# Layer 1: the final layer norm's sum of squares (ScalarE) and reciprocal root (GpSimd) move one pipeline step later, with a separate scratch output

A Trainium2 kernel in raw Bass, reviewed for correctness before it was run.

## The reference

~~~python
import numpy as np
import jax
import jax.numpy as jnp
def _softmax(x, axis=-1):
    return jax.nn.softmax(x, axis=axis)
def _gelu(x):
    return jax.nn.gelu(x, approximate=True)
def _silu(x):
    return jax.nn.silu(x)
def _sigmoid(x):
    return jax.nn.sigmoid(x)
def _layernorm(x, axis=-1, eps=1e-05):
    m = jnp.mean(x, axis=axis, keepdims=True)
    v = jnp.var(x, axis=axis, keepdims=True)
    return (x - m) / jnp.sqrt(v + eps)
def _scatter_add(tgt, idx, src, axis=0):
    return tgt.at[idx].add(src)
def _segment_sum(src, seg, n):
    return jax.ops.segment_sum(src, seg, n)
kernel_name = 'mk_adj_resnorm_d2_adj_r2_d7da6c'
def setup_inputs(seed: int=0):
    np.random.seed(seed)
    _w = jnp.asarray
    def _rec_inputs():
        import jax
        import jax.numpy as jnp
        _gk = jax.random.key(seed)
        x = -0.0001538 + 1 * jax.random.normal(jax.random.fold_in(_gk, 1), (128, 64, 384), jnp.float32)
        _a = jax.random.bernoulli(jax.random.fold_in(_gk, 2), 0.0625, (128, 64, 64))
        _a = jnp.logical_or(_a, jnp.swapaxes(_a, -1, -2))
        _a = jnp.logical_or(_a, jnp.eye(64, dtype=bool))
        _af = _a.astype(jnp.float32)
        _af = _af * jax.random.uniform(jax.random.fold_in(_gk, 3), (128, 64, 64), jnp.float32, 0.05, 5.06092)
        adj = _af
        return (x, adj)
    x, adj = _rec_inputs()
    def _L0_gnn_setup():
        import jax, jax.numpy as jnp
        import numpy as np
        D_MODEL = 384
        NHEADS = 8
        D_FF = 1536
        B, N = (8, 512)
        EPS = 1e-06
        def _rmsnorm(x, alpha, gamma):
            x = x * jax.lax.rsqrt(jnp.mean(x * x, axis=-1, keepdims=True) + EPS)
            return alpha * x + gamma
        key = jax.random.key(seed)
        ks = jax.random.split(key, 10)
        d, f = (D_MODEL, D_FF)
        s = 1.0 / np.sqrt(d)
        inp = {'x': jax.random.normal(ks[0], (B, N, d), dtype=jnp.float32), 'attn_bias': jax.random.normal(ks[1], (B, N, N), dtype=jnp.float32), 'wq': jax.random.normal(ks[2], (d, d), dtype=jnp.float32) * s, 'bq': jnp.zeros((d,), jnp.float32), 'wk': jax.random.normal(ks[3], (d, d), dtype=jnp.float32) * s, 'bk': jnp.zeros((d,), jnp.float32), 'wv': jax.random.normal(ks[4], (d, d), dtype=jnp.float32) * s, 'bv': jnp.zeros((d,), jnp.float32), 'wo': jax.random.normal(ks[5], (d, d), dtype=jnp.float32) * s, 'bo': jnp.zeros((d,), jnp.float32), 'w1': jax.random.normal(ks[6], (d, f), dtype=jnp.float32) * s, 'b1': jnp.zeros((f,), jnp.float32), 'w2': jax.random.normal(ks[7], (f, d), dtype=jnp.float32) * (1.0 / np.sqrt(f)), 'b2': jnp.zeros((d,), jnp.float32), 'alpha1': jnp.ones((d,), jnp.float32), 'gamma1': jnp.ones((d,), jnp.float32), 'alpha2': jnp.ones((d,), jnp.float32), 'gamma2': jnp.ones((d,), jnp.float32)}
        return inp
    _L0_gnn_all = _L0_gnn_setup()
    _L0_gnn_in = {k: v for k, v in _L0_gnn_all.items() if k in ('wq', 'bq', 'wk', 'bk', 'wv', 'bv', 'wo', 'bo', 'w1', 'b1', 'w2', 'b2', 'alpha1', 'gamma1', 'alpha2', 'gamma2')}
    del _L0_gnn_all
    def _L1_gnn_setup():
        import jax, jax.numpy as jnp
        import numpy as np
        NUM_HEADS = 12
        HIDDEN = 384
        HEAD = HIDDEN // NUM_HEADS
        B, N = (16, 256)
        key = jax.random.key(seed)
        ks = jax.random.split(key, 9)
        s = 0.02
        return {'x': jax.random.normal(ks[0], (B, N, HIDDEN), jnp.float32), 'spatial_encoding': jax.random.normal(ks[1], (B, N, N), jnp.float32), 'edge_encoding': jax.random.normal(ks[2], (B, N, N), jnp.float32), 'Wq': jax.random.normal(ks[3], (HIDDEN, HIDDEN), jnp.float32) * s, 'Wk': jax.random.normal(ks[4], (HIDDEN, HIDDEN), jnp.float32) * s, 'Wv': jax.random.normal(ks[5], (HIDDEN, HIDDEN), jnp.float32) * s, 'bv': jax.random.normal(ks[6], (HIDDEN,), jnp.float32) * s, 'Wo': jax.random.normal(ks[7], (HIDDEN, HIDDEN), jnp.float32) * s, 'bo': jax.random.normal(ks[8], (HIDDEN,), jnp.float32) * s}
    _L1_gnn_all = _L1_gnn_setup()
    _L1_gnn_in = {k: v for k, v in _L1_gnn_all.items() if k in ('Wq', 'Wk', 'Wv', 'bv', 'Wo', 'bo')}
    del _L1_gnn_all
    return {'x': x, 'adj': adj, 'L0_gnn_wq': _L0_gnn_in['wq'], 'L0_gnn_bq': _L0_gnn_in['bq'], 'L0_gnn_wk': _L0_gnn_in['wk'], 'L0_gnn_bk': _L0_gnn_in['bk'], 'L0_gnn_wv': _L0_gnn_in['wv'], 'L0_gnn_bv': _L0_gnn_in['bv'], 'L0_gnn_wo': _L0_gnn_in['wo'], 'L0_gnn_bo': _L0_gnn_in['bo'], 'L0_gnn_w1': _L0_gnn_in['w1'], 'L0_gnn_b1': _L0_gnn_in['b1'], 'L0_gnn_w2': _L0_gnn_in['w2'], 'L0_gnn_b2': _L0_gnn_in['b2'], 'L0_gnn_alpha1': _L0_gnn_in['alpha1'], 'L0_gnn_gamma1': _L0_gnn_in['gamma1'], 'L0_gnn_alpha2': _L0_gnn_in['alpha2'], 'L0_gnn_gamma2': _L0_gnn_in['gamma2'], 'L1_gnn_Wq': _L1_gnn_in['Wq'], 'L1_gnn_Wk': _L1_gnn_in['Wk'], 'L1_gnn_Wv': _L1_gnn_in['Wv'], 'L1_gnn_bv': _L1_gnn_in['bv'], 'L1_gnn_Wo': _L1_gnn_in['Wo'], 'L1_gnn_bo': _L1_gnn_in['bo']}
def reference(x, adj, L0_gnn_wq, L0_gnn_bq, L0_gnn_wk, L0_gnn_bk, L0_gnn_wv, L0_gnn_bv, L0_gnn_wo, L0_gnn_bo, L0_gnn_w1, L0_gnn_b1, L0_gnn_w2, L0_gnn_b2, L0_gnn_alpha1, L0_gnn_gamma1, L0_gnn_alpha2, L0_gnn_gamma2, L1_gnn_Wq, L1_gnn_Wk, L1_gnn_Wv, L1_gnn_bv, L1_gnn_Wo, L1_gnn_bo):
    import jax
    import jax.numpy as jnp
    def _L0_gnn_ref(x, attn_bias, wq, bq, wk, bk, wv, bv, wo, bo, w1, b1, w2, b2, alpha1, gamma1, alpha2, gamma2):
        import jax, jax.numpy as jnp
        import numpy as np
        D_MODEL = 384
        NHEADS = 8
        D_FF = 1536
        B, N = (8, 512)
        EPS = 1e-06
        def _rmsnorm(x, alpha, gamma):
            x = x * jax.lax.rsqrt(jnp.mean(x * x, axis=-1, keepdims=True) + EPS)
            return alpha * x + gamma
        b, n, d = x.shape
        h = NHEADS
        dh = d // h
        scaling = dh ** (-0.5)
        def split_heads(t):
            return t.reshape(b, n, h, dh).transpose(0, 2, 1, 3)
        q = split_heads(x @ wq + bq)
        k = split_heads(x @ wk + bk)
        v = split_heads(x @ wv + bv)
        scores = jnp.einsum('bhqd,bhkd->bhqk', q, k) * scaling
        scores = scores + attn_bias[:, None, :, :]
        attn = jax.nn.softmax(scores, axis=-1)
        ctx = jnp.einsum('bhij,bhjd->bhid', attn, v)
        ctx = ctx.transpose(0, 2, 1, 3).reshape(b, n, d)
        attn_out = ctx @ wo + bo
        x = _rmsnorm(x + attn_out, alpha1, gamma1)
        ff = jax.nn.silu(x @ w1 + b1) @ w2 + b2
        x = _rmsnorm(x + ff, alpha2, gamma2)
        return x
    def _L1_gnn_ref(x, spatial_encoding, edge_encoding, Wq, Wk, Wv, bv, Wo, bo):
        import jax, jax.numpy as jnp
        import numpy as np
        NUM_HEADS = 12
        HIDDEN = 384
        HEAD = HIDDEN // NUM_HEADS
        B, N = (16, 256)
        b, n, h = x.shape
        scale = jnp.asarray(HIDDEN, x.dtype) ** (-0.5)
        q = (x @ Wq.T).reshape(b, n, NUM_HEADS, HEAD)
        k = (x @ Wk.T).reshape(b, n, NUM_HEADS, HEAD)
        v = (x @ Wv.T + bv).reshape(b, n, NUM_HEADS, HEAD)
        bias = (spatial_encoding + edge_encoding)[:, None]
        scores = jnp.einsum('bqhd,bkhd->bhqk', q, k) * scale + bias
        row_nonzero = jnp.any(scores != 0, axis=-1, keepdims=True)
        scores = jnp.where(row_nonzero, scores, -jnp.inf)
        p = jax.nn.softmax(scores, axis=-1)
        p = jnp.nan_to_num(p)
        out = jnp.einsum('bhqk,bkhd->bqhd', p, v).reshape(b, n, h)
        return out @ Wo.T + bo
    x = _layernorm(x + _L0_gnn_ref(x, adj, L0_gnn_wq, L0_gnn_bq, L0_gnn_wk, L0_gnn_bk, L0_gnn_wv, L0_gnn_bv, L0_gnn_wo, L0_gnn_bo, L0_gnn_w1, L0_gnn_b1, L0_gnn_w2, L0_gnn_b2, L0_gnn_alpha1, L0_gnn_gamma1, L0_gnn_alpha2, L0_gnn_gamma2), axis=-1)
    x = _layernorm(x + _L1_gnn_ref(x, adj, adj, L1_gnn_Wq, L1_gnn_Wk, L1_gnn_Wv, L1_gnn_bv, L1_gnn_Wo, L1_gnn_bo), axis=-1)
    return x
_drawn_inputs = setup_inputs
def setup_inputs(seed=0):
    import zlib
    import numpy as np
    out = dict(_drawn_inputs(seed))
    spreads = {'L0_gnn_bq': (0.0, 0.642),
     'L0_gnn_bk': (0.0, 0.8),
     'L0_gnn_bv': (0.0, 0.1),
     'L0_gnn_bo': (0.0, 0.1),
     'L0_gnn_b1': (0.0, 0.335),
     'L0_gnn_b2': (0.0, 0.1),
     'L0_gnn_alpha1': (1.0, 0.2),
     'L0_gnn_gamma1': (1.0, 0.2),
     'L0_gnn_alpha2': (1.0, 0.2),
     'L0_gnn_gamma2': (1.0, 0.2)}
    factors = {'L1_gnn_Wq': 8.0, 'L1_gnn_Wk': 8.0, 'L1_gnn_bv': 6.316, 'L1_gnn_bo': 3.0}
    for name, (base, spread) in spreads.items():
        noise = np.random.default_rng([zlib.crc32(name.encode()), seed]).standard_normal(out[name].shape)
        drawn = base * np.exp(spread * noise) if base else spread * noise
        out[name] = jnp.asarray(drawn.astype(out[name].dtype))
    for name, factor in factors.items():
        out[name] = (out[name] * factor).astype(out[name].dtype)
    return out
~~~

## The kernel before

This version passed the check below.

Parts that the change does not touch are left out, as marked.

~~~python
from contextlib import ExitStack
import concourse.bass as bass
from concourse import mybir
F32 = mybir.dt.float32
F32R = mybir.dt.float32r
ALU = mybir.AluOpType
ACT = mybir.ActivationFunctionType
AX_X = mybir.AxisListType.X
P = 128
GRAPHS, NODES, D = 128, 64, 384
TOKENS = GRAPHS * NODES
TILES = 2
GROUP = TILES * P
GB = GROUP // NODES
NG = TOKENS // GROUP
KT = D // P
H0, H1 = 8, 12
DH0, DH1 = D // H0, D // H1
F = 1536
FC = F // P
FP = FC // 2
RING = 3
EPS_RMS, EPS_LN = 1e-6, 1e-5
ROOT = float(D) ** -0.5
# ... lines 25 to 39 left out
def layer0(nc, block, sem, x, xT, adj, w, w_next, x2, shared):
    VW = DH0 + 1
    VE = H0 // 2 * VW
    with ExitStack() as ctx:
        def sb(name, shape, dt=F32):
            return ctx.enter_context(nc.sbuf_tensor(name, shape, dt))
        bank = [ctx.enter_context(nc.psum_tensor(f"a_bank{i}", [P, 512], F32)) for i in range(8)]
        A, B, ACC = bank[0:3], bank[3:6], bank[6:8]
        wide = {"wq": D, "wk": D, "wv": 2 * VE, "wo": D, "w1": F, "w2": D}
        tall = {n: FC if n == "w2" else KT for n in wide}
        W = {n: [sb(f"a_{n}_{s}", [P, tall[n], wide[n]], F32R) for s in ("hi", "lo")] for n in ("w1", "w2")}
# ... lines 51 to 69 left out
        STAGE_AT = sum(n for name, n in sizes[:[name for name, _ in sizes].index("q")])
        xt_raw = v["xt_raw"]
        x_bo, x_res, ctxt, x1, x1_b2, z = (
            v[n].rearrange("p (t d) -> p t d", t=TILES) for n in ("x_bo", "x_res", "ctx", "x1", "x1_b2", "z"))
        q = v["q"].rearrange("p (k n) -> p k n", k=KT)
# ... lines 75 to 89 left out
        rstd1, rstd2, rstd3 = (sb(f"a_rstd{i}", [P, TILES]) for i in (1, 2, 3))
        zsum, nmean, nmean_c = (sb(f"a_{n}", [P, TILES]) for n in ("zsum", "nmean", "nmean_c"))
        bias_loaded, const_loaded, row_set = sem("bias_loaded"), sem("const_loaded"), sem("row_set")
        xt_loaded, x_loaded, res_loaded, adj_loaded, x2_stored = (
# ... lines 94 to 111 left out
        SLOT = KT * 2 * shared["VE1"]
# ... lines 113 to 148 left out
        N_BIAS = 5 + 2
        N_CONST = 3 + len(rows) - 1 + 2
        last = {}
        @block.sync
        def _(sp):
# ... lines 154 to 209 left out
            def load_third():
                sp.wait_ge(third_set, 1)
                for i, piece in enumerate(third):
                    load_piece(sp, piece, third_loaded[i], DH1)
            def step(g, att=True, ffn=True, late=True, more=True):
                if att:
                    if more:
                        load_xt(g + 1)
                    if not ffn:
# ... lines 219 to 223 left out
                    if not ffn:
# ... lines 225 to 227 left out
                        load_parts("w2", range(4, FC))
                    if more:
                        load_adj(g + 1)
                elif ffn:
                    load_third()
                if late:
                    store(g - 2)
                if ffn:
                    load_res(g - 1)
                if att and more:
                    load_x(g + 1)
            step(0, ffn=False, late=False)
            step(1, late=False)
            with sp.Fori(2, NG - 1) as g:
                step(g)
            step(NG - 1, more=False)
            step(NG, att=False)
            last["sync"] = lambda: store(NG - 1)
        @block.tensor
        def _(pe):
# ... lines 248 to 280 left out
            def scores(g, t, ffn):
# ... lines 282 to 289 left out
                for k in range(KT):
                    b0, b1_, h = SPAN0[k]
                    for s in range(2):
                        n = TILES * t + s
                        r = pe.matmul(out[64 * s:64 * s + 64, h * NODES:(h + b1_ - b0) * NODES],
                                      q[:, k, n * NODES:(n + 1) * NODES],
                                      k_blocks[:, n, b0:b1_, :].rearrange("p b n -> p (b n)"),
                                      start=k == 0, stop=k == KT - 1, skip_group_check=True)
                r.then_inc(s_mm, 1)
            def turn_p(g, t):
# ... lines 300 to 307 left out
            def pv(g, t):
# ... lines 309 to 314 left out
                for h in range(H0 // 2):
                    for s in range(2):
                        n = TILES * t + s
                        vv = v_pairs[:, n, :].rearrange("p (r h c) -> p h r c", r=2, h=H0 // 2)[:, h]
                        r = pe.matmul(out[64 * s:64 * s + 64, h * 2 * VW:(h + 1) * 2 * VW].rearrange("p (r c) -> p r c", r=2),
                                      pt[:, t, h * P + 64 * s:h * P + 64 * s + 64], vv, start=True, stop=True,
                                      skip_group_check=True)
                r.then_inc(pv_mm, 1)
            def turn_ctx(g, t):
# ... lines 324 to 326 left out
                for k in range(KT):
                    r = pe.transpose(B[1 + t][:, k * P:(k + 1) * P], ctxt[:, t, k * P:(k + 1) * P], ident[:])
                r.then_inc(ct_mm, 1)
            def attn_out(g, t):
# ... lines 331 to 360 left out
            def ffn2(f, p):
# ... lines 362 to 372 left out
                r.then_inc(f2_mm, 1)
            def step(g, att=True, ffn=True, more=True):
                f = g - 1
                if att and not (isinstance(g, int) and g == 1):
# ... lines 377 to 420 left out
            with pe.Fori(2, NG - 1) as g:
                step(g)
            step(NG - 1, more=False)
            step(NG, att=False)
        @block.scalar
        def _(act):
# ... lines 427 to 437 left out
            def take_q(g):
                wait(act, s_mm, TILES * g)
                act.wait_ge(qk_mm, 3 * g + 1)
                for m in range(2):
                    r = act.activation(q[:, m, :], A[0][:, m * GROUP:(m + 1) * GROUP], ACT.Identity, bias=bq[:, m:m + 1])
                r.then_inc(q_done, 1)
                act.wait_ge(qk_mm, 3 * g + 2)
                act.activation(q[:, 2, :], A[1][:, 0:GROUP], ACT.Identity, bias=bq[:, 2:3])
                for b in range(*SPAN0[0][:2]):
                    r = act.activation(k_blocks[:, :, b, :], A[1][:, GROUP:2 * GROUP].rearrange("p (g n) -> p g n", g=GB),
                                       ACT.Identity, bias=kbias[:, b:b + 1], scale=mask[:, b:b + 1])
                r.then_inc(q_done, 1)
            def keep_v(g, t):
# ... lines 451 to 459 left out
            def hidden(f, p):
# ... lines 461 to 464 left out
                for s in range(2):
                    m = 2 * p + s
                    r = act.activation(silu[:, p % 2, s * GROUP:(s + 1) * GROUP], A[p % 3][:, s * GROUP:(s + 1) * GROUP],
                                       ACT.Silu, bias=b1[:, m:m + 1])
                r.then_inc(silu_done, 1)
                act.wait_ge(silu_done, FP * f + p + 1)
# ... lines 471 to 479 left out
            def ctxt_high(g, t):
                act.wait_ge(ct_mm, TILES * g + t + 1)
                wait(act, o_mm, TILES * (g - 1) + t + 1)
                act.activation(ctx_t[0][:, t, :], B[1 + t][:, 0:D], ACT.Copy).then_inc(ctxt_hi, 1)
            def square(src, done, out, result, n, t, junk, bias=0.0):
                act.wait_ge(done, n)
                act.activation(junk, src[:, t, :], ACT.Square, bias=bias, scale=ROOT, accum_out=out[:, t:t + 1]).then_inc(result, 1)
            def mean_square(f):
                for t in range(TILES):
                    square(z, y2_done, ssq2, sq2_done, TILES * f + t + 1, t, silu[:, t, 0:D])
            def variance(e):
                for t in range(TILES):
                    square(z, mean_done, ssq3, sq3_done, 2 * (e + 1), t, ctxt[:, t, :], bias=nmean_c[:, t:t + 1])
            high(first[0], first_loaded[0], w_hi)
            split_x(0)
# ... lines 495 to 497 left out
            act.wait_ge(kbias_set, 1)
            def step(g, att=True, ffn=True, late=True, more=True):
                f, e = g - 1, g - 2
                fresh = att and not ffn
# ... lines 502 to 506 left out
                if ffn and isinstance(f, int) and f == 0:
                    part_high("w2", range(8, FC))
                if late:
                    variance(e)
                if ffn:
# ... lines 512 to 537 left out
                if fresh:
                    part_high("w2", range(0, 4))
                elif att and more:
                    split_x(g + 1)
                if att:
# ... lines 543 to 548 left out
                if att:
                    for t in range(TILES):
                        square(x1, y1_done, ssq1, sq1_done, TILES * g + t + 1, t, ctxt[:, t, :])
                if fresh:
                    part_high("w2", range(4, 8))
# ... lines 554 to 556 left out
                if ffn and att:
                    mean_square(f)
            step(0, ffn=False, late=False)
            step(1, late=False)
            with act.Fori(2, NG - 1) as g:
                step(g)
            step(NG - 1, more=False)
            step(NG, att=False)
            last["scalar"] = (lambda: mean_square(NG - 1), lambda: variance(NG - 1))
        @block.vector
        def _(dve):
# ... lines 568 to 622 left out
            def take_ctx(g, t):
# ... lines 624 to 627 left out
                wait(dve, ct_mm, TILES * (g - 1) + t + 1)
                dve.tensor_tensor(ctxt[:, t, :].rearrange("p (h c) -> p h c", h=H0), o[:, :, 0:DH0],
                                  rden[:, t, :].unsqueeze(2).broadcast_to([P, H0, DH0]), ALU.mult).then_inc(ctx_done, 1)
            def ctxt_low(g, t):
# ... lines 632 to 651 left out
            def rms_norm(e):
# ... lines 653 to 662 left out
                dve.tensor_scalar(nmean[:], zsum[:], -1.0 / D, None, ALU.mult).then_inc(mean_done, 1)
                dve.tensor_scalar(nmean_c[:], zsum[:], -ROOT / D, None, ALU.mult).then_inc(mean_done, 1)
            def layer_norm(e):
                dve.wait_ge(rstd3_done, e + 1)
# ... lines 667 to 678 left out
            r.then_inc(kbias_set, 1)
            def step(g, att=True, ffn=True, late=True, more=True):
                f, e = g - 1, g - 2
                fresh = att and not ffn
# ... lines 683 to 691 left out
                elif ffn:
                    dve.wait_ge(o_mm, TILES * NG)
                    dve.memset(stage(third[2]), 0.0).then_inc(third_set, 1)
                if late:
                    layer_norm(e)
                if ffn:
# ... lines 698 to 713 left out
                if ffn:
                    if not att:
                        low(third[1], third_hi, 2, third_lo)
                    hidden_low(f, 4)
                if att and more and not fresh:
                    split_x(g + 1)
                if att:
# ... lines 721 to 745 left out
                if ffn and att:
                    rms_norm(f)
            step(0, ffn=False, late=False)
            step(1, late=False)
            with dve.Fori(2, NG - 1) as g:
                step(g)
            step(NG - 1, more=False)
            step(NG, att=False)
            last["vector"] = (lambda: rms_norm(NG - 1), lambda: layer_norm(NG - 1))
        @block.gpsimd
        def _(pool):
# ... lines 757 to 774 left out
            def bias_res(e):
# ... lines 776 to 778 left out
                r.then_inc(xres_done, 1)
            def root(g, mean_sq, ready, ms, ms_done, eps, out, done):
                pool.wait_ge(ready, TILES * (g + 1))
                pool.tensor_tensor(ms[:], mean_sq[:], eps[:], ALU.add).then_inc(ms_done, 1)
                pool.wait_ge(ms_done, g + 1)
                pool.tensor_tensor(out[:], ms[:], half[:], ALU.pow).then_inc(done, 1)
            def step(g, att=True, ffn=True, late=True, more=True):
                f, e = g - 1, g - 2
                if late:
                    root(e, ssq3, sq3_done, ms3, ms3_done, eps_ln, rstd3, rstd3_done)
                if ffn:
                    bias_res(f)
# ... lines 791 to 797 left out
                if att:
                    root(g, ssq1, sq1_done, ms1, ms1_done, eps_rms, rstd1, rstd1_done)
                    for t in range(TILES):
                        pool.wait_ge(x1_scaled, TILES * g + t + 1)
                        add_row(x1, "gamma1", t).then_inc(x1_done, 1)
                if ffn:
                    root(f, ssq2, sq2_done, ms2, ms2_done, eps_rms, rstd2, rstd2_done)
                if att:
                    for t in range(TILES):
                        pool.wait_ge(x1_done, TILES * g + t + 1)
                        wait(pool, y2_done, TILES * (g - 1) + t + 1)
                        pool.tensor_tensor(x1_b2[:, t, :], x1[:, t, :], rows["b2"][:], ALU.add).then_inc(x1b2_done, 1)
            step(0, ffn=False, late=False)
            step(1, late=False)
            with pool.Fori(2, NG - 1) as g:
                step(g)
            step(NG - 1, more=False)
            step(NG, att=False)
            last["gpsimd"] = lambda: root(NG - 1, ssq3, sq3_done, ms3, ms3_done, eps_ln, rstd3, rstd3_done)
    return last, {"f1_mm": (f1_mm, FP * NG), "silu_done": (silu_done, FP * NG), "y2_done": (y2_done, TILES * NG),
                  "third_lo": (third_lo, len(third)), "x2_stored": x2_stored}
def layer1(nc, block, sem, x2, adj, out, shared, last, free):
    VW = DH1 + 1
    VE = H1 // 2 * VW
    S = H1 * NODES
    with ExitStack() as ctx:
        def sb(name, shape, dt=F32):
            return ctx.enter_context(nc.sbuf_tensor(name, shape, dt))
        one = [ctx.enter_context(nc.psum_tensor(f"b_bank{i}", [P, 512], F32)) for i in range(4)]
        two = [ctx.enter_context(nc.psum_tensor(f"b_banks{i}", [P, 1024], F32)) for i in range(2)]
        W = {n: shared["W"][n.lower()] for n in ("Wq", "Wk", "Wv", "Wo")}
        ident, mask, bo = shared["ident"], shared["mask"], shared["bo"]
        half, eps_ln, bv = shared["half"], shared["eps_ln"], shared["bv"]
        x_in, res, y = sb("b_x", [P, TILES, D]), sb("b_res", [P, TILES, D]), sb("b_y", [P, TILES, D])
        adj_in, bias = sb("b_adj", [P, TILES, NODES]), sb("b_bias", [P, TILES, NODES])
        v_pairs = sb("b_v_pairs", [P, GB, 2 * VE])
        xt = [sb(f"b_xt_{s}", [P, KT, GROUP], F32R) for s in ("hi", "lo")]
        q = sb("b_q", [P, KT, GROUP])
        k_blocks = sb("b_k_blocks", [P, GB, NB1, NODES])
        v_nat = sb("b_v_nat", [P, TILES, 2 * VE])
        score, prob, pt = (sb(f"b_{n}", [P, TILES, S]) for n in ("score", "p", "pt"))
        ctxt = sb("b_ctx", [P, TILES, D])
        ctx_t = [sb(f"b_ctxt_{s}", [P, TILES, D], F32R) for s in ("hi", "lo")]
        smax, samax, rden = (sb(f"b_{n}", [P, TILES, H1]) for n in ("smax", "samax", "rden"))
        ysum, nmean, nmean_c, ssq = (sb(f"b_{n}", [P, TILES]) for n in ("ysum", "nmean", "nmean_c", "ssq"))
        var, rstd = sb("b_var", [P, TILES]), sb("b_rstd", [P, TILES])
        pairs_zeroed = sem("b_pairs_zeroed")
        x_loaded, res_loaded, adj_loaded, out_stored = (sem("b_" + n) for n in (
            "x_loaded", "res_loaded", "adj_loaded", "out_stored"))
        v_swapped = [sem(f"b_v_swapped{t}") for t in range(TILES)]
        xt_mm, qk_mm, v_mm, s_mm, pt_mm, pv_mm, ct_mm, o_mm = (sem("b_" + n) for n in (
            "xt_mm", "qk_mm", "v_mm", "s_mm", "pt_mm", "pv_mm", "ct_mm", "o_mm"))
        xt_hi, q_done, exp_done, pt_done, ctxt_hi = (sem("b_" + n) for n in (
            "xt_hi", "q_done", "exp_done", "pt_done", "ctxt_hi"))
        xt_lo, k_done, v_done, biased, maxed, magnitude, rden_done, rden_masked, ctx_done, ctxt_lo = (
            sem("b_" + n) for n in ("xt_lo", "k_done", "v_done", "biased", "maxed", "magnitude", "rden_done",
                                    "rden_masked", "ctx_done", "ctxt_lo"))
        y_done, mean_done, out_done, sq_done = (sem("b_" + n) for n in ("y_done", "mean_done", "out_done", "sq_done"))
        bias_done, v_kept, shifted, var_done, rstd_done, res_done = (sem("b_" + n) for n in (
            "bias_done", "v_kept", "shifted", "var_done", "rstd_done", "res_done"))
        @block.sync
        def _(sp):
            def load_x(g):
                wait(sp, xt_mm, TILES * g)
                sp.dma_start(x_in[:], x2[g]).then_inc(x_loaded, 16)
            def load_res(g):
                wait(sp, y_done, TILES * g)
                sp.dma_start(res[:], x2[g]).then_inc(res_loaded, 16)
            def load_adj(g):
                wait(sp, bias_done, g)
                sp.dma_start(adj_in[:], adj[g]).then_inc(adj_loaded, 16)
            def swap_v(g, t):
                a, b = TILES * t, TILES * t + 1
                sp.wait_ge(v_done, TILES * g + t + 1)
                sp.dma_start(v_pairs[64:P, a, VE:2 * VE], v_nat[0:64, t, VE:2 * VE]).then_inc(v_swapped[t], 16)
                sp.dma_start(v_pairs[0:64, b, 0:VE], v_nat[64:P, t, 0:VE]).then_inc(v_swapped[t], 16)
            def store(g):
                sp.wait_ge(out_done, TILES * (g + 1))
                sp.dma_start(out[g], y[:]).then_inc(out_stored, 16)
            sp.wait_ge(*free["f1_mm"])
            sp.wait_ge(free["x2_stored"], 16 * (NG - 1))
            load_x(0)
            load_adj(0)
            def step(g, front=True, back=True, late=True, more=True):
                if front and more:
                    load_x(g + 1)
                if front and not back:
                    last["sync"]()
                if late:
                    store(g - 2)
                if back:
                    load_res(g - 1)
                if front:
                    for t in range(TILES):
                        swap_v(g, t)
                    if more:
                        load_adj(g + 1)
            step(0, back=False, late=False)
            sp.wait_ge(free["x2_stored"], 16 * NG)
            step(1, late=False)
            with sp.Fori(2, NG - 1) as g:
                step(g)
            step(NG - 1, more=False)
            step(NG, front=False)
            step(NG + 1, front=False, back=False)
            sp.wait_ge(out_stored, 16 * NG)
        @block.tensor
        def _(pe):
# ... lines 906 to 938 left out
            def scores(g, t, back):
# ... lines 940 to 943 left out
                for k in range(KT):
                    b0, b1_, h = SPAN1[k]
                    for s in range(2):
                        n = TILES * t + s
                        r = pe.matmul(two[t][64 * s:64 * s + 64, h * NODES:(h + b1_ - b0) * NODES],
                                      q[:, k, n * NODES:(n + 1) * NODES],
                                      k_blocks[:, n, b0:b1_, :].rearrange("p b n -> p (b n)"),
                                      start=True, stop=True, skip_group_check=True)
                r.then_inc(s_mm, 1)
            def turn_p(g, t):
# ... lines 954 to 959 left out
            def pv(g, t, front):
# ... lines 961 to 965 left out
                for s in range(2):
                    for h in range(H1 // 2):
                        n = TILES * t + s
                        vv = v_pairs[:, n, :].rearrange("p (r h c) -> p h r c", r=2, h=H1 // 2)[:, h]
                        r = pe.matmul(one[1 + t][64 * s:64 * s + 64, h * 2 * VW:(h + 1) * 2 * VW].rearrange("p (r c) -> p r c", r=2),
                                      pt[:, t, h * P + 64 * s:h * P + 64 * s + 64], vv, start=True, stop=True,
                                      skip_group_check=True)
                r.then_inc(pv_mm, 1)
            def turn_ctx(g, t, front):
# ... lines 975 to 977 left out
                for k in range(KT):
                    r = pe.transpose(one[3 if t == 0 else 0][:, k * P:(k + 1) * P], ctxt[:, t, k * P:(k + 1) * P], ident[:])
                r.then_inc(ct_mm, 1)
            def attn_out(g, t, front):
# ... lines 982 to 993 left out
            pe.wait_ge(*free["y2_done"])
            def step(g, front=True, back=True, more=True):
                b = g - 1
                if front:
# ... lines 998 to 1008 left out
                if back:
                    turn_ctx(b, 0, front)
                if front and more:
                    for t in range(TILES):
                        if back:
# ... lines 1014 to 1023 left out
            step(0, back=False)
            step(1)
            with pe.Fori(2, NG - 1) as g:
                step(g)
            step(NG - 1, more=False)
            step(NG, front=False)
        @block.scalar
        def _(act):
            def xt_high(g, t):
                act.wait_ge(xt_mm, TILES * g + t + 1)
                wait(act, v_mm, TILES * g)
                act.activation(xt[0][:, :, t * P:(t + 1) * P], one[1 + t][:, 0:D].rearrange("p (k n) -> p k n", k=KT),
                               ACT.Copy).then_inc(xt_hi, 1)
            def take_q(g):
                wait(act, s_mm, TILES * g)
                act.wait_ge(qk_mm, 3 * g + 1)
                act.activation(q[:, 0:2, :].rearrange("p k n -> p (k n)"), one[0][:], ACT.Copy).then_inc(q_done, 1)
                act.wait_ge(qk_mm, 3 * g + 2)
                act.activation(q[:, 2, :], one[1][:, 0:GROUP], ACT.Copy)
                for b in range(*SPAN1[0][:2]):
                    r = act.activation(k_blocks[:, :, b, :], one[1][:, GROUP:2 * GROUP].rearrange("p (g n) -> p g n", g=GB),
                                       ACT.Copy, scale=mask[:, b:b + 1])
                r.then_inc(q_done, 1)
            def keep_v(g, t):
                a, b = TILES * t, TILES * t + 1
                act.wait_ge(v_done, TILES * g + t + 1)
                act.activation(v_pairs[0:64, a, 0:VE], v_nat[0:64, t, 0:VE], ACT.Copy)
                act.activation(v_pairs[64:P, b, VE:2 * VE], v_nat[64:P, t, VE:2 * VE], ACT.Copy).then_inc(v_kept, 1)
            def exp(g, t):
                act.wait_ge(shifted, TILES * g + t + 1)
                act.activation(prob[:, t, :], prob[:, t, :], ACT.Exp).then_inc(exp_done, 1)
            def take_pt(g, t):
                act.wait_ge(pt_mm, TILES * g + t + 1)
                wait(act, pv_mm, TILES * (g - 1) + t + 1)
                act.activation(pt[:, t, :], two[t][:, 0:S], ACT.Copy).then_inc(pt_done, 1)
            def ctxt_high(g, t):
                act.wait_ge(ct_mm, TILES * g + t + 1)
                wait(act, o_mm, TILES * (g - 1) + t + 1)
                act.activation(ctx_t[0][:, t, :], one[3 if t == 0 else 0][:, 0:D], ACT.Copy).then_inc(ctxt_hi, 1)
            def square(g, t):
                act.wait_ge(mean_done, 2 * (g + 1))
                act.activation(ctxt[:, t, :], y[:, t, :], ACT.Square, bias=nmean_c[:, t:t + 1], scale=ROOT,
                               accum_out=ssq[:, t:t + 1]).then_inc(sq_done, 1)
            for t in range(TILES):
                xt_high(0, t)
            last["scalar"][0]()
            act.wait_ge(pairs_zeroed, 1)
            def step(g, front=True, back=True, more=True):
                b = g - 1
                if front:
                    take_q(g)
                if front and not back:
                    last["scalar"][1]()
                if back:
                    for t in range(TILES):
                        take_pt(b, t)
                if front:
                    for t in range(TILES):
                        keep_v(g, t)
                if back:
                    ctxt_high(b, 0)
                if front and more:
                    for t in range(TILES):
                        xt_high(g + 1, t)
                if back:
                    ctxt_high(b, 1)
                if front:
                    for t in range(TILES):
                        exp(g, t)
                if back:
                    for t in range(TILES):
                        square(b, t)
            step(0, back=False)
            step(1)
            with act.Fori(2, NG - 1) as g:
                step(g)
            step(NG - 1, more=False)
            step(NG, front=False)
        @block.vector
        def _(dve):
            def xt_low(g, t):
                dve.wait_ge(xt_hi, TILES * g + t + 1)
                hi, lo = (xt[j][:, :, t * P:(t + 1) * P] for j in range(2))
                dve.tensor_tensor(lo, one[1 + t][:, 0:D].rearrange("p (k n) -> p k n", k=KT), hi.bitcast(F32),
                                  ALU.subtract).then_inc(xt_lo, 1)
            def take_k(g):
                dve.wait_ge(qk_mm, 3 * g + 3)
                wait(dve, s_mm, TILES * g)
                for k in (1, 2):
                    for b in range(*SPAN1[k][:2]):
                        r = dve.tensor_scalar(k_blocks[:, :, b, :],
                                              one[2][:, (k - 1) * GROUP:k * GROUP].rearrange("p (g n) -> p g n", g=GB),
                                              mask[:, b:b + 1], None, ALU.mult)
                r.then_inc(k_done, 1)
            def take_v(g, t):
                dve.wait_ge(v_mm, TILES * g + t + 1)
                wait(dve, v_swapped[t], 32 * g)
                wait(dve, v_kept, TILES * (g - 1) + t + 1)
                wait(dve, pv_mm, TILES * (g - 1) + t + 1)
                dve.tensor_tensor(v_nat[:, t, :], one[3 if t == 0 else 0][:, 0:2 * VE],
                                  bv[:].rearrange("p r h c -> p (r h c)"), ALU.add).then_inc(v_done, 1)
            def soften(g, t):
                s = score[:, t, :].rearrange("p (h n) -> p h n", h=H1)
                dve.wait_ge(s_mm, TILES * g + t + 1)
                if t == 0:
                    dve.wait_ge(bias_done, g + 1)
                wait(dve, shifted, TILES * (g - 1) + t + 1)
                dve.scalar_tensor_tensor(out=s, in0=two[t][:, 0:S].rearrange("p (h n) -> p h n", h=H1), scalar=SCALE1,
                                         in1=bias[:, t, :].unsqueeze(1).broadcast_to([P, H1, NODES]),
                                         op0=ALU.mult, op1=ALU.add).then_inc(biased, 1)
                dve.wait_ge(biased, TILES * g + t + 1)
                dve.tensor_reduce(smax[:, t, :], s, AX_X, ALU.max).then_inc(maxed, 1)
                wait(dve, rden_masked, TILES * (g - 1) + t + 1)
                dve.tensor_reduce(samax[:, t, :], s, AX_X, ALU.max, apply_absolute_value=True).then_inc(magnitude, 1)
            def take_ctx(g, t):
                o = one[1 + t][:, 0:2 * VE].rearrange("p (h c) -> p h c", c=VW)
                dve.wait_ge(pv_mm, TILES * g + t + 1)
                dve.reciprocal(rden[:, t, :], o[:, :, DH1]).then_inc(rden_done, 1)
                dve.wait_ge(rden_done, TILES * g + t + 1)
                dve.wait_ge(magnitude, TILES * g + t + 1)
# ... lines 1144 to 1146 left out
                wait(dve, ct_mm, TILES * (g - 1) + t + 1)
                dve.tensor_tensor(ctxt[:, t, :].rearrange("p (h c) -> p h c", h=H1), o[:, :, 0:DH1],
                                  rden[:, t, :].unsqueeze(2).broadcast_to([P, H1, DH1]), ALU.mult).then_inc(ctx_done, 1)
            def ctxt_low(g, t):
# ... lines 1151 to 1153 left out
            def finish(g):
# ... lines 1155 to 1162 left out
                dve.tensor_scalar(nmean[:], ysum[:], -1.0 / D, None, ALU.mult).then_inc(mean_done, 1)
                dve.tensor_scalar(nmean_c[:], ysum[:], -ROOT / D, None, ALU.mult).then_inc(mean_done, 1)
            def norm(g):
                dve.wait_ge(rstd_done, g + 1)
# ... lines 1167 to 1172 left out
            dve.memset(v_pairs[:], 0.0).then_inc(pairs_zeroed, 1)
            def step(g, front=True, back=True, late=True, more=True):
                b = g - 1
                if front:
# ... lines 1177 to 1184 left out
                if front:
                    take_v(g, 1)
                if late:
                    norm(g - 2)
                if back:
                    ctxt_low(b, 0)
                if front and more:
                    for t in range(TILES):
                        xt_low(g + 1, t)
                if back:
                    ctxt_low(b, 1)
                if front:
                    for t in range(TILES):
                        soften(g, t)
                if back:
                    finish(b)
            step(0, back=False, late=False)
            step(1, late=False)
            with dve.Fori(2, NG - 1) as g:
                step(g)
            step(NG - 1, more=False)
            step(NG, front=False)
            step(NG + 1, front=False, back=False)
        @block.gpsimd
        def _(pool):
            def double_adj(g):
                pool.wait_ge(adj_loaded, 16 * (g + 1))
                wait(pool, biased, TILES * g)
                pool.tensor_tensor(bias[:], adj_in[:], adj_in[:], ALU.add).then_inc(bias_done, 1)
            def bias_res(g):
                pool.wait_ge(res_loaded, 16 * (g + 1))
                for t in range(TILES):
                    r = pool.tensor_tensor(res[:, t, :], res[:, t, :], bo[:], ALU.add)
                r.then_inc(res_done, 1)
            def shift(g, t):
                s, p = (b[:, t, :].rearrange("p (h n) -> p h n", h=H1) for b in (score, prob))
                pool.wait_ge(maxed, TILES * g + t + 1)
                wait(pool, pt_mm, TILES * (g - 1) + t + 1)
                pool.tensor_tensor(p, s, smax[:, t, :].unsqueeze(2).broadcast_to([P, H1, NODES]),
                                   ALU.subtract).then_inc(shifted, 1)
            def root(g):
                pool.wait_ge(sq_done, TILES * (g + 1))
                pool.tensor_tensor(var[:], ssq[:], eps_ln[:], ALU.add).then_inc(var_done, 1)
                pool.wait_ge(var_done, g + 1)
                pool.tensor_tensor(rstd[:], var[:], half[:], ALU.pow).then_inc(rstd_done, 1)
            def step(g, front=True, back=True, more=True):
                if front and not back:
                    last["gpsimd"]()
                if front:
                    double_adj(g)
                if back:
                    bias_res(g - 1)
                if front:
                    for t in range(TILES):
                        shift(g, t)
                if back:
                    root(g - 1)
            step(0, back=False)
            step(1)
            with pool.Fori(2, NG - 1) as g:
                step(g)
            step(NG - 1, more=False)
            step(NG, front=False)
def program(nc, a, out):
    x2 = nc.dram_tensor("x2", (TOKENS, D), F32).ap()
    def groups(ap):
        return ap.rearrange("(g t p) d -> g p t d", t=TILES, p=P)
    xT = a["xT"].rearrange("(k p) (g n) -> k g p n", p=P, n=GROUP)
    w0 = {n: a[f"L0_gnn_{n}"] for n in ("wq", "bq", "wk", "bk", "wv", "bv", "wo", "bo", "w1", "b1", "w2", "b2",
                                        "alpha1", "gamma1", "alpha2", "gamma2")}
    w0 |= {"ident": a["ident"], "mask0": a["mask0"]}
    w1 = {n: a[f"L1_gnn_{n}"] for n in ("Wq", "Wk", "Wv", "Wo")}
    w0 |= {"mask1": a["mask1"], "bv1": a["L1_gnn_bv"], "bo1": a["L1_gnn_bo"]}
    VE1 = H1 // 2 * (DH1 + 1)
    with ExitStack() as ctx:
        def sb(name, shape, dt=F32):
            return ctx.enter_context(nc.sbuf_tensor(name, shape, dt))
        def sem(name):
            return ctx.enter_context(nc.semaphore(name))
        shared = {"W": {n: [sb(f"{n}_{s}", [P, KT, 2 * VE1 if n == "wv" else D], F32R) for s in ("hi", "lo")]
                        for n in ("wq", "wk", "wv", "wo")},
                  "ident": sb("ident", [P, P]), "mask": sb("mask_l1", [P, NB1]), "bo": sb("bo_l1", [P, D]),
                  "bv": sb("bv_l1", [P, 2, H1 // 2, DH1 + 1]), "VE1": VE1}
        shared |= {n: sb(n, [P, TILES]) for n in ("half", "eps_rms", "eps_ln")}
        block = ctx.enter_context(nc.Block())
        last, free = layer0(nc, block, sem, groups(a["x"]), xT, groups(a["adj"]), w0, w1, groups(x2), shared)
        layer1(nc, block, sem, groups(x2), groups(a["adj"]), groups(out), shared, last, free)
def kernel(**inputs):
    import numpy as np
    import concourse.bacc as bacc
    from concourse.bass_utils import run_bass_kernel_spmd
    def block_mask(heads, blocks):
        rows = np.arange(P)[:, None]
        tile = np.array([t for t, _ in blocks])[None, :]
        head = np.array([h for _, h in blocks])[None, :]
        return ((rows + P * tile) // (D // heads) == head).astype(np.float32)
    host = {}
    for name, value in inputs.items():
        value = np.asarray(value)
        if name in ("x", "adj"):
            value = value.reshape(TOKENS, -1)
        elif name.startswith("L1_gnn_W"):
            value = value.T
        elif name in ("L0_gnn_bq", "L0_gnn_bk", "L0_gnn_b1"):
            value = value.reshape(-1, P).T
# ... lines 1290 to 1296 left out
    for name, value in host.items():
        arrays[f"in_{name}"] = value
        args[name] = nc.dram_tensor(f"in_{name}", value.shape, F32, kind="ExternalInput").ap()
    out = nc.dram_tensor("out", (TOKENS, D), F32, kind="ExternalOutput").ap()
# ... lines 1301 to 1304 left out
~~~

## The change

The last layer norm of layer 1 made ScalarE and GpSimd wait at the end of every step for VectorE's `finish`. The change defers `square` and `root` to the next step, just ahead of the `norm` that consumes them, so that `take_q`, `take_pt` and `double_adj` can start earlier. The elementwise result of the Square is discarded. It now goes to its own `b_unused` buffer, because at the new place `ctxt` already belongs to the next group. A `late` flag and one extra epilogue step drain the last group.

~~~diff
--- before.py
+++ after.py
@@ -835,9 +835,9 @@
         q = sb("b_q", [P, KT, GROUP])
         k_blocks = sb("b_k_blocks", [P, GB, NB1, NODES])
         v_nat = sb("b_v_nat", [P, TILES, 2 * VE])
         score, prob, pt = (sb(f"b_{n}", [P, TILES, S]) for n in ("score", "p", "pt"))
-        ctxt = sb("b_ctx", [P, TILES, D])
+        ctxt, unused = sb("b_ctx", [P, TILES, D]), sb("b_unused", [P, D])
         ctx_t = [sb(f"b_ctxt_{s}", [P, TILES, D], F32R) for s in ("hi", "lo")]
         smax, samax, rden = (sb(f"b_{n}", [P, TILES, H1]) for n in ("smax", "samax", "rden"))
         ysum, nmean, nmean_c, ssq = (sb(f"b_{n}", [P, TILES]) for n in ("ysum", "nmean", "nmean_c", "ssq"))
         var, rstd = sb("b_var", [P, TILES]), sb("b_rstd", [P, TILES])
@@ -1061,23 +1061,26 @@
                 wait(act, o_mm, TILES * (g - 1) + t + 1)
                 act.activation(ctx_t[0][:, t, :], one[3 if t == 0 else 0][:, 0:D], ACT.Copy).then_inc(ctxt_hi, 1)
             def square(g, t):
                 act.wait_ge(mean_done, 2 * (g + 1))
-                act.activation(ctxt[:, t, :], y[:, t, :], ACT.Square, bias=nmean_c[:, t:t + 1], scale=ROOT,
+                act.activation(unused[:], y[:, t, :], ACT.Square, bias=nmean_c[:, t:t + 1], scale=ROOT,
                                accum_out=ssq[:, t:t + 1]).then_inc(sq_done, 1)
             for t in range(TILES):
                 xt_high(0, t)
             last["scalar"][0]()
             act.wait_ge(pairs_zeroed, 1)
-            def step(g, front=True, back=True, more=True):
+            def step(g, front=True, back=True, late=True, more=True):
                 b = g - 1
                 if front:
                     take_q(g)
                 if front and not back:
                     last["scalar"][1]()
                 if back:
                     for t in range(TILES):
                         take_pt(b, t)
+                if late:
+                    for t in range(TILES):
+                        square(g - 2, t)
                 if front:
                     for t in range(TILES):
                         keep_v(g, t)
                 if back:
@@ -1089,17 +1092,15 @@
                     ctxt_high(b, 1)
                 if front:
                     for t in range(TILES):
                         exp(g, t)
-                if back:
-                    for t in range(TILES):
-                        square(b, t)
-            step(0, back=False)
-            step(1)
+            step(0, back=False, late=False)
+            step(1, late=False)
             with act.Fori(2, NG - 1) as g:
                 step(g)
             step(NG - 1, more=False)
             step(NG, front=False)
+            step(NG + 1, front=False, back=False)
         @block.vector
         def _(dve):
             def xt_low(g, t):
                 dve.wait_ge(xt_hi, TILES * g + t + 1)
@@ -1226,26 +1227,27 @@
                 pool.wait_ge(sq_done, TILES * (g + 1))
                 pool.tensor_tensor(var[:], ssq[:], eps_ln[:], ALU.add).then_inc(var_done, 1)
                 pool.wait_ge(var_done, g + 1)
                 pool.tensor_tensor(rstd[:], var[:], half[:], ALU.pow).then_inc(rstd_done, 1)
-            def step(g, front=True, back=True, more=True):
+            def step(g, front=True, back=True, late=True, more=True):
                 if front and not back:
                     last["gpsimd"]()
                 if front:
                     double_adj(g)
+                if late:
+                    root(g - 2)
                 if back:
                     bias_res(g - 1)
                 if front:
                     for t in range(TILES):
                         shift(g, t)
-                if back:
-                    root(g - 1)
-            step(0, back=False)
-            step(1)
+            step(0, back=False, late=False)
+            step(1, late=False)
             with pool.Fori(2, NG - 1) as g:
                 step(g)
             step(NG - 1, more=False)
             step(NG, front=False)
+            step(NG + 1, front=False, back=False)
 def program(nc, a, out):
     x2 = nc.dram_tensor("x2", (TOKENS, D), F32).ap()
     def groups(ap):
         return ap.rearrange("(g t p) d -> g p t d", t=TILES, p=P)
~~~

## The check

The check is the build for the chip, then a run in the instruction-level simulator with its race detector on. The run must end, and the outputs must be finite and agree with the reference within bounds. The ways it can end:

A. it passes
B. a data race: two accesses to the same memory (SBUF, PSUM or DRAM) that nothing orders, a PSUM bank conflict among them
C. a semaphore race: a wait that different increments can meet, or an increment or clear that is not ordered with a wait and can change what the wait sees
D. deadlock or hang: instructions wait on each other for ever, whether the build finds the cycle, the simulator stops, or the run times out
E. NaN or inf turns up in an output or on the way
F. wrong values: finite, but they differ from the reference by more than the check allows
G. a read of memory that was never written or still holds another tile's data, or an access out of bounds
H. the build refuses the kernel: no space, an operand or instruction that the hardware rules do not allow, or a check of the builder such as low-precision accumulation
I. the chip stops the program with an error

## The review, before the run

**Trip counts.** ScalarE and GpSimd pass `late=False` in steps 0 and 1. The `Fori(2, NG - 1)` loop then handles groups 0 to NG-4. Steps NG-1, NG and NG+1 handle NG-3, NG-2 and NG-1. That gives NG groups, two `sq_done` increments each, and one `var_done` and one `rstd_done` each. These totals match `TILES * (g + 1)` in `root` and `g + 1` in `norm`. Step NG+1 has `front=False`, so the `last[...]` hooks do not run twice.

**Deadlock.** In ScalarE step g, `square(g-2)` waits for `mean_done >= 2*(g-1)`, set by `finish(g-2)` at the end of VectorE step g-1. That `finish` needs attention output, residual and store from step g-1 only. GpSimd's `root(g-2)` then needs ScalarE step g up to `take_pt(g-1)`, which uses `exp_done(g-1)` from the step before. VectorE's `norm(g-2)` follows, then SP's `store(g-2)`. `bias_res(g-1)` and `shift(g)` now queue behind `root(g-2)`. Nothing upstream of that root needs them, so no cycle appears.

**`y`, `nmean_c`, `ssq`, `rstd`.** `finish(g-1)` overwrites `y` and `nmean_c` at the end of VectorE step g. That is after `norm(g-2)` has waited on `rstd_done`, which follows both squares. The next `square` waits on `mean_done` from that `finish`, so `root` has already read `ssq`. The next `root` therefore also follows the `norm` that read `rstd`.

**Ordering lost by the move.** `take_q(g)` and `take_pt(g-1)` no longer run behind the wait on `finish(g-2)`. Their own hazards have direct waits: `s_mm` and `qk_mm` for `q`, `k_blocks` and the PSUM reads, and `pt_mm` and `pv_mm` for `pt` and `two[t]`. The hidden PE code writes the first projection before any step-g ScalarE increment. It therefore cannot have depended on the old `square` for `one[0]`. `keep_v` and everything after it still follow the square. `double_adj(g)` waits on `biased` and `adj_loaded` itself.

**`ctxt`.** Squaring into `ctxt` after `take_pt(g-1)` would have collided with `take_ctx(g-1)`. The separate buffer removes that collision, leaving VectorE as writer and the transposes as readers, ordered by `ctx_done` and `ct_mm`.

**Space and overlap with layer 0.** Layer 1 reuses layer 0's memory, and the insertion shifts every later tensor by 1536 bytes per partition. Layer 0 begins with `w1` and `w2`, hi and lo, at 4 × 18432 = 73728 bytes. If allocation is sequential, `b_unused` sits at about 62752–64288 and layer 1 ends near 70800. Everything shifted stays inside `w2` lo. The first writes there descend from PE work issued after `pe.wait_ge(*free["y2_done"])`.

**Numerics and uninitialised reads.** The arithmetic is unchanged. `b_unused` is never read, and `ssq` columns are written before `root` reads them.

**Least trusted place.** `square(g, 0)` and `square(g, 1)` both write all of `unused[:]`, back to back on ScalarE, with no wait on `sq_done` between them. The old code used distinct `ctxt[:, t, :]` slices. From one trip to the next the writes are ordered through `sq_done`, `root`, `norm` and `mean_done`; inside a trip only program order separates them.

The code guards same-engine read-after-write explicitly (`biased`, `rden_done`, `var_done`), and the Trainium skill's VectorE page documents that hazard. This case is write-after-write of dead data. The skill's PSUM page calls the ScalarE queue strict FIFO. The earlier version already let a later ScalarE completion stand for an earlier one: `pt_done` was the visible path ordering the old `ctxt` scratch write before `take_ctx`. In-order completion should cover this pair too. A detector that demands completion before start for every conflict would report it.

Chances: A 58%, B 33%, C 1%, D 3%, E 1%, F 1%, G 1%, H 1%, I 1%.

Forecast: A

## The result

The version failed with a data race.

~~~text
RaceCondition: Single-core race (core 0)
WRITE(b_unused) without proper synchronization with prior op WRITE(b_unused) which is Activation instruction #1448, but this WRITE is only synchronized with Activation instructions through #1439.
Prior Instruction I-3820 : ACT Activation wait:S[b_mean_done]>=R[Activation_tmp_3799] out=[dt.float32@b_unused_set:[[384, 128], [1, 384]], dt.float32@b_ssq_set:[[2, 128], [1, 1]]] in=[dt.float32@b_y_set:[[768, 128], [1, 384]], dt.float32@b_nmean_c_set:[[2, 128], [1, 1]], 0.05103103630798288, 0] func=ActivationFunctionType.Square  update:S[b_sq_done]++1
Current Instruction I-3822 : ACT Activation wait:S[b_mean_done]>=R[Activation_tmp_3799] out=[dt.float32@b_unused_set:[[384, 128], [1, 384]], dt.float32@b_ssq_set+1:[[2, 128], [1, 1]]] in=[dt.float32@b_y_set+384:[[768, 128], [1, 384]], dt.float32@b_nmean_c_set+1:[[2, 128], [1, 1]], 0.05103103630798288, 0] func=ActivationFunctionType.Square  update:S[b_sq_done]++1
~~~

## The repair

A later version passed the same check. Against the failing version:

~~~diff
--- before.py
+++ after.py
@@ -830,19 +830,19 @@
         half, eps_ln, bv = shared["half"], shared["eps_ln"], shared["bv"]
         x_in, res, y = sb("b_x", [P, TILES, D]), sb("b_res", [P, TILES, D]), sb("b_y", [P, TILES, D])
         adj_in, bias = sb("b_adj", [P, TILES, NODES]), sb("b_bias", [P, TILES, NODES])
         v_pairs = sb("b_v_pairs", [P, GB, 2 * VE])
         xt = [sb(f"b_xt_{s}", [P, KT, GROUP], F32R) for s in ("hi", "lo")]
         q = sb("b_q", [P, KT, GROUP])
         k_blocks = sb("b_k_blocks", [P, GB, NB1, NODES])
         v_nat = sb("b_v_nat", [P, TILES, 2 * VE])
         score, prob, pt = (sb(f"b_{n}", [P, TILES, S]) for n in ("score", "p", "pt"))
-        ctxt, unused = sb("b_ctx", [P, TILES, D]), sb("b_unused", [P, D])
+        ctxt, unused = sb("b_ctx", [P, TILES, D]), sb("b_unused", [P, TILES, D])
         ctx_t = [sb(f"b_ctxt_{s}", [P, TILES, D], F32R) for s in ("hi", "lo")]
         smax, samax, rden = (sb(f"b_{n}", [P, TILES, H1]) for n in ("smax", "samax", "rden"))
         ysum, nmean, nmean_c, ssq = (sb(f"b_{n}", [P, TILES]) for n in ("ysum", "nmean", "nmean_c", "ssq"))
         var, rstd = sb("b_var", [P, TILES]), sb("b_rstd", [P, TILES])
         pairs_zeroed = sem("b_pairs_zeroed")
         x_loaded, res_loaded, adj_loaded, out_stored = (sem("b_" + n) for n in (
             "x_loaded", "res_loaded", "adj_loaded", "out_stored"))
         v_swapped = [sem(f"b_v_swapped{t}") for t in range(TILES)]
         xt_mm, qk_mm, v_mm, s_mm, pt_mm, pv_mm, ct_mm, o_mm = (sem("b_" + n) for n in (
@@ -1056,19 +1056,19 @@
                 act.wait_ge(pt_mm, TILES * g + t + 1)
                 wait(act, pv_mm, TILES * (g - 1) + t + 1)
                 act.activation(pt[:, t, :], two[t][:, 0:S], ACT.Copy).then_inc(pt_done, 1)
             def ctxt_high(g, t):
                 act.wait_ge(ct_mm, TILES * g + t + 1)
                 wait(act, o_mm, TILES * (g - 1) + t + 1)
                 act.activation(ctx_t[0][:, t, :], one[3 if t == 0 else 0][:, 0:D], ACT.Copy).then_inc(ctxt_hi, 1)
             def square(g, t):
                 act.wait_ge(mean_done, 2 * (g + 1))
-                act.activation(unused[:], y[:, t, :], ACT.Square, bias=nmean_c[:, t:t + 1], scale=ROOT,
+                act.activation(unused[:, t, :], y[:, t, :], ACT.Square, bias=nmean_c[:, t:t + 1], scale=ROOT,
                                accum_out=ssq[:, t:t + 1]).then_inc(sq_done, 1)
             for t in range(TILES):
                 xt_high(0, t)
             last["scalar"][0]()
             act.wait_ge(pairs_zeroed, 1)
             def step(g, front=True, back=True, late=True, more=True):
                 b = g - 1
                 if front:
                     take_q(g)
~~~

## Which parts matter

Each of these was run through the same check:

- only the part of the repair at lines 839 to 839 (from `ctxt, unused = sb("b_ctx", [P, TILES, D]), sb("b_unused", [P, D])`) of the failing version: was refused by the build ("AssertionError: activation free size mismatch: AP[0] has 768 elements per partition, AP[1] has 384 elements per partition /   line 1030, in layer1: @block.scalar /   line 1099, in _: step(g)")
- only the part of the repair at lines 1065 to 1065 (from `act.activation(unused[:], y[:, t, :], ACT.Square, bias=nmean_c[:, t:t `) of the failing version: was refused by the build ("IndexError: too many indices for AP: access pattern is 2-dimensional, but 3 were indexed /   line 1030, in layer1: @block.scalar /   line 1099, in _: step(g)")

## Why

The change gives layer 1 one scratch tile for a discarded result: `sb("b_unused", [P, D])`. `square` writes all of it with `act.activation(unused[:], y[:, t, :], ACT.Square, ...`. The new code in `step` calls it once for each `t`:

`for t in range(TILES): square(g - 2, t)`

With `TILES = 2`, two successive ScalarE activations write the same 384 floats on all 128 partitions.

The tool's two instructions are this pair. I-3820 reads `b_y_set` and `b_nmean_c_set` at offset 0 and accumulates into `b_ssq_set`, so it is `t = 0`. I-3822 reads `b_y_set+384` and accumulates into `b_ssq_set+1`, so it is `t = 1`. Their `y` slices and `ssq` columns are disjoint, so only `b_unused` conflicts.

Both wait on `b_mean_done` against the same register, `R[Activation_tmp_3799]`. The second wait therefore brings no knowledge that the first did not. It concerns increments by VectorE's `finish`, which come before both squares. The first square does increment `sq_done`, but ScalarE does not wait for that increment before the second.

The tool counts the first square as Activation instruction #1448, and the second write as synchronized only through #1439. The eight instructions between fit the code. `take_q` has six activations if `SPAN1[0]` covers the four 32-wide heads of the first 128 rows, and `take_pt` adds two. Number 1439 would then be the last `exp` of the step before, seen through the `pt_mm` waits in `take_pt`. This count is an inference, since `SPAN1` and the PE side of `pt_mm` are not printed. The message does not name the trip. The register-held wait places the pair in the `Fori` body, and the pair is unordered in the same way on every trip.

The version before wrote `ctxt[:, t, :]`, so the two squares never shared bytes.

The repair has two lines. One widens the tile to `[P, TILES, D]`; the other writes `unused[:, t, :]`. Neither works alone. With only the wider tile, `unused[:]` has 768 elements per partition against 384, and the build refuses it. With only the index, a two-dimensional tile takes three indices, and the build refuses that too. Together they are one edit. It removes the conflict itself, because the two writes no longer touch the same bytes.

Reuse of one slice on a later trip is ordered in the code. `sq_done` leads to `root`, `rstd_done` to `norm`, and the later `finish` on VectorE to `mean_done`, on which the next `square` waits. The repaired version keeps the deferred `square` and `root`, the `late` flags and the extra epilogue steps unchanged, and it passes. The move itself was therefore not at fault.

A wait on `sq_done` between the two squares, with the single tile kept, should also order them: not run. The run does not show whether the detector would accept any other form of same-engine ordering.

## On a chip

The code suggests that only the checker objects: `b_unused` is never read, and the results that matter go to separate columns of `ssq`. The objection is not empty as a rule, since the Trainium skill's "ScalarE: Activation LUTs" states that back-to-back ACTIVATEs overlap by about 93 ns. No chip run is shown.

## The review in hindsight

The review found the exact pair, said that nothing waits on `sq_done` between the two writes, and added that a strict detector "would report it". It gave B 33% and still chose A.

The wrong step is "In-order completion should cover this pair too." In-order completion lets a later increment stand for earlier instructions. The tool's own "through #1439" counts a prefix in that way. On ScalarE, however, it helps only someone who waits on an increment. The second square waits on nothing after the first, so its start was never tied to the first one's end. The `pt_done` precedent concerned another engine that did wait, and did not carry over. Calling the bytes dead did not help either, because the detector compares accesses without asking who reads them.

The printed code held a stronger sign. Every other discarded Square output in the printed code is indexed by `t`: the old `ctxt[:, t, :]`, and in layer 0 `silu[:, t, 0:D]` in `mean_square`, `ctxt[:, t, :]` in `variance`, and `ctxt[:, t, :]` for `x1`. The new tile was the only one that dropped the index.

The trip counts, the deadlock analysis and the ordering from trip to trip were sound, as the repaired version's pass agrees.

## What to carry to other kernels

When a discarded output moves to a new scratch tile, check that the tile keeps every index the old destination had. For two ScalarE writes to the same bytes, look between them for an explicit drain or a wait that follows from the increment of the first one or of a later activation, directly or through other engines, or give them disjoint slices; for this pair the detector accepted neither program order nor the fact that nobody reads the data. Two waits on the same semaphore value order nothing between the instructions that carry them.
